# A change to a kernel

A Trainium2 kernel in raw Bass. Each change is traced through the code before it is run; then its result is given, and at the end why.

## The inputs

From the reference program:

~~~python
kernel_name = 'mk_adj_preln_d2_adj_r2_0a3ae3'
_drawn_inputs = setup_inputs
def setup_inputs(seed: int=0):
    np.random.seed(seed)
    _w = jnp.asarray
    def _rec_inputs():
        import jax
        import jax.numpy as jnp
        _gk = jax.random.key(seed)
        x = -9.806e-05 + 1 * jax.random.normal(jax.random.fold_in(_gk, 1), (4096, 64), jnp.float32)
        _a = jax.random.bernoulli(jax.random.fold_in(_gk, 2), 0.000976562, (4096, 4096))
        _a = jnp.logical_or(_a, jnp.swapaxes(_a, -1, -2))
        _a = jnp.logical_or(_a, jnp.eye(4096, dtype=bool))
        adj = _a.astype(jnp.int32)
        return (x, adj)
    x, adj = _rec_inputs()
    def _L0_gnn_setup():
        import jax, jax.numpy as jnp
        import numpy as np
        ALPHA = 0.2
        NEG_BIG = -9000000000000000.0
        key = jax.random.key(seed)
        k1, k2, k3, k4, k5 = jax.random.split(key, 5)
        N, M, F_in, F_out = (4096, 4096, 64, 64)
        item_embs = jax.random.normal(k1, (N, F_in), dtype=jnp.float32)
        entity_embs = jax.random.normal(k2, (M, F_in), dtype=jnp.float32)
        adj = jax.random.randint(k3, (N, M), 0, 2, dtype=jnp.int32)
        W = jax.random.normal(k4, (F_in, F_out), dtype=jnp.float32)
        a = jax.random.normal(k5, (2 * F_out, 1), dtype=jnp.float32)
        return {'item_embs': item_embs, 'entity_embs': entity_embs, 'adj': adj, 'W': W, 'a': a}
    _L0_gnn_all = _L0_gnn_setup()
    _L0_gnn_in = {k: v for k, v in _L0_gnn_all.items() if k in ('entity_embs', 'W', 'a')}
    del _L0_gnn_all
    def _L1_gnn_setup():
        import jax, jax.numpy as jnp
        import numpy as np
        N = 8192
        D = 64
        key = jax.random.key(seed)
        kx, ka = jax.random.split(key)
        x = jax.random.normal(kx, (N, D), dtype=jnp.float32)
        adj = jax.random.randint(ka, (N, N), 0, 2, dtype=jnp.int32)
        return {'x': x, 'adj': adj}
    _L1_gnn_all = _L1_gnn_setup()
    _L1_gnn_in = {k: v for k, v in _L1_gnn_all.items() if k in ()}
    del _L1_gnn_all
    return {'x': x, 'adj': adj, 'L0_gnn_entity_embs': _L0_gnn_in['entity_embs'], 'L0_gnn_W': _L0_gnn_in['W'], 'L0_gnn_a': _L0_gnn_in['a']}
def setup_inputs(seed=0):
    import zlib
    import numpy as np
    out = dict(_drawn_inputs(seed))
    spreads = {}
    factors = {}
    for name, (base, spread) in spreads.items():
        noise = np.random.default_rng([zlib.crc32(name.encode()), seed]).standard_normal(out[name].shape)
        drawn = base * np.exp(spread * noise) if base else spread * noise
        out[name] = jnp.asarray(drawn.astype(out[name].dtype))
    for name, factor in factors.items():
        out[name] = (out[name] * factor).astype(out[name].dtype)
    return out
~~~

## The kernel

This version passes the check below. Parts that the changes do not touch are left out, as marked.

~~~python
from contextlib import ExitStack
import concourse.bass as bass
from concourse import mybir
P = 128
F32 = mybir.dt.float32
BF16 = mybir.dt.bfloat16
# ... lines 7 to 12 stand in the diff
ALPHA = 0.2
EPS = 1e-5
HALF = 512
# ... lines 16 to 22 stand in the diff
SHIFT = 13
# ... lines 24 to 44 stand in the diff
    NP = NH // 2
    NT = M // P
    IT = N // P
    NQ = NT // 4
    first = [sum(HALVES[:b]) for b in range(NB + 1)]
    chunk0 = [f * NQ for f in first]
    NC = chunk0[NB]
    NC_STEPS = [NT * m // 2 for m in HALVES]
    start_of = [sum(NC_STEPS[:b]) for b in range(NB + 1)]
    STEPS_ALL = start_of[NB]
    def width(b):
        return HALVES[b] * HALF
# ... lines 57 to 59 left out
    def single(b):
        return HALVES[b] == 1
    def pair(b):
# ... lines 63 to 72 stand in the diff
        return max(b for b in range(NB) if chunk0[b] <= q)
    def step_of(p):
        b = block_of(p)
# ... lines 76 to 84 stand in the diff
    def read_at(b):
        return sum_at(b, NQ - 1) + 1
# ... lines 87 to 99 left out
    with ctx:
        def sb(name, shape, dt):
            return ctx.enter_context(nc.sbuf_tensor(name, shape, dt))
        def ps(name, shape, dt=F32):
# ... lines 104 to 115 stand in the diff
        enta = sb("enta", [P, NT, D + 1], F32)
        h3 = sb("h3", [P, IT, 3 * D], BF16)
        gtab = sb("gtab", [P, NT, KC], BF16)
        num = sb("num", [P, HALF], F32)
        ta = sb("ta", [P, HALF], F32)
        tm = sb("tm", [P, HALF], F32)
        rs = sb("rs", [P, HALF], F32)
        rows = sb("rows", [P, HALF], F32)
        mats = sb("mats", [P, 5, P], F32)
        eyeb = sb("eyeb", [P, P], BF16)
        onesf = sb("onesf", [P, P], F32)
# ... lines 127 to 156 stand in the diff
        pick = mats[:, 3]
        both = mats[:, 4, 0:D]
        four = mats[:, 4, D:D + 32]
        mean2 = mean.rearrange("p (s d) -> p s d", s=2)[:, :, 0]
        inv = rows[D:P]
# ... lines 162 to 196 stand in the diff
        rowp = pa[:, 3]
        def acc2(b):
            return pb[:, (2, 1)[b % 2]]
        dens = pb[:, 0]
# ... lines 201 to 203 left out
        def bank_s(i):
            return (rowp, turned)[i]
# ... lines 206 to 209 left out
        esums = pb[:, 3, 0:4 * (D + 1)]
        def bank_c(p):
            return pa[:, 1] if p == 0 else pb[:, 3]
        ld_w = sem("ld_w")
# ... lines 214 to 221 stand in the diff
        dve_chain = sem("dve_chain")
        pool_chain = sem("pool_chain")
        arep_ready = sem("arep_ready")
        wrow_ps = sem("wrow_ps")
        wrow_sb = sem("wrow_sb")
        w1_sb = sem("w1_sb")
        w8_ready = sem("w8_ready")
        m2_ready = sem("m2_ready")
        m2t_ps = sem("m2t_ps")
# ... lines 231 to 233 left out
        tb_ready = sem("tb_ready")
# ... lines 235 to 248 left out
        s8_ready = sem("s8_ready")
# ... lines 250 to 252 left out
        um_ready = sem("um_ready")
        vb_ready = sem("vb_ready")
# ... lines 255 to 261 stand in the diff
        den_sb = sem("den_sb")
        num_sb = sem("num_sb")
# ... lines 264 to 268 left out
        a_ready = sem("a_ready")
# ... lines 270 to 284 left out
        own_ready = sem("own_ready")
        piece_done = sem("piece_done")
        part_ready = sem("part_ready")
# ... lines 288 to 293 left out
        OWN = [v for v, (p, j) in enumerate(ORDER) if j // 2 == p]
        def own_at(v):
            return PIECE_AT[v] - 3
# ... lines 297 to 303 stand in the diff
            sp.dma_start(xs[:], xt).then_inc(ld_x, 16)
            for p in range(NP):
                sp.wait_ge(out_ready, p + 1)
                sp.dma_start(out[p], yp[:, p, 0:HALF]).then_inc(out_done, 16)
            sp.wait_ge(out_done, 16 * NP)
        @block.gpsimd
        def _(pool):
            g = nc.gpsimd
            steps = [0]
            def link(ins):
                steps[0] += 1
# ... lines 315 to 349 stand in the diff
            def deviations_first(p):
# ... lines 351 to 361 stand in the diff
            pool.wait_ge(esum_sb, 1)
            def third(k, dst):
                return g.tensor_tensor(dst, esp[:, 0], eyef[:, k:k + 1].to_broadcast([P, D + 1]), ALU.mult)
# ... lines 365 to 376 left out
            g.tensor_tensor(esp[:, 1], esp[:, 1], esum[:, 1], ALU.add).then_inc(esp_ready, 1)
            def deviations(b):
                pool.wait_ge(var_sb, b + 1)
                link(g.tensor_scalar(rstd[:], rstd[:], 1.0, EPS, ALU.mult, ALU.add))
                g.tensor_tensor(rstd[:], rstd[:], mhalf[:], ALU.pow).then_inc(rstd_ready, 1)
# ... lines 382 to 402 stand in the diff
                    if w < PIECES and n == own_at(w):
                        own(w)
            for w in OWN[4:6]:
                own(w)
            deviations(NP - 1)
            for w in OWN[6:]:
                own(w)
        @block.scalar
# ... lines 411 to 431 stand in the diff
            def sums_out(b):
                act.wait_ge(pv_done, start_of[b + 1])
                if single(b):
                    if b == 0:
                        act.wait_ge(esp_ready, 1)
                    sc.copy((tm, rs)[b][:], dens).then_inc(den_sb, 2)
                    sc.copy((ta, num)[b][:], acc2(b)).then_inc(num_sb, 2)
# ... lines 439 to 465 left out
            def normed_again(b):
# ... lines 467 to 469 left out
                for c in range(SUB):
                    for s in range(2):
                        k = c * 2 + s
                        e = sc.activation(hh[:, s * SUB + c], turned[:, k * D:(k + 1) * D], ACT.Copy,
                                          scale=rstd[:, k:k + 1])
                e.then_inc(hh_ready, 1)
            def highs(b):
                hh, at = natural(b)
                act.wait_ge(hh_ready, b + 1)
                sc.copy(h3[:, at, 0:D], hh).then_inc(hi_ready, 1)
            def middles(b):
                hh, at = natural(b)
                act.wait_ge(rest_ready, b + 1)
# ... lines 483 to 489 stand in the diff
                sc.activation(h0[:, p], bank_n(p), ACT.Relu).then_inc(x0_relu, 1)
# ... lines 491 to 507 left out
            sc.copy(ta[:, 0:4 * (D + 1)], esums).then_inc(esum_sb, 1)
# ... lines 509 to 523 stand in the diff
                if b >= 1 and jt == 1:
# ... lines 525 to 556 left out
        def _(dve):
            v = nc.vector
            steps = [0]
            def link(ins):
                steps[0] += 1
                ins.then_inc(dve_chain, 1)
                dve.wait_ge(dve_chain, steps[0])
            def normed(p):
                dve.wait_ge(rstd0_ps, p + 1)
                dve.wait_ge(x0_relu, p + 1)
                v.tensor_tensor(h0[:, p], h0[:, p], bank_n(p), ALU.mult).then_inc(h0_ready, 1)
            dve.wait_ge(ld_w, 32)
# ... lines 569 to 580 stand in the diff
            dve.wait_ge(lim_ps, 1)
            link(v.tensor_copy(lim[:, 0:2], turned[:, 3 * P:3 * P + 2]))
            link(v.tensor_tensor(lim[:, 2:3], lim[:, 0:1], lim[:, 1:2], ALU.add))
# ... lines 584 to 589 left out
            link(v.tensor_tensor(kq[:, 3], kq[:, 0], kq[:, 2], ALU.subtract))
            link(v.tensor_scalar(kq[:, 1], kq[:, 3], 0.5, float(STEPS), ALU.add, ALU.mult))
            link(v.tensor_scalar(kq[:, 0], kq[:, 1], ROUND, None, ALU.add))
# ... lines 593 to 608 stand in the diff
                sums = pa[:, k:k + HALVES[b]].rearrange("p k i -> p (k i)").bitcast(I32)
                dve.wait_ge(g_done, (b + 1) * NQ)
                if b >= 1:
                    dve.wait_ge(gt_ps, first[b])
                link(v.tensor_scalar(gmax[:, 0:W], sums, wk[:], None, ALU.min))
                v.scalar_tensor_tensor(out=gmax[:, 0:W], in0=sums, scalar=2.0 ** -23 / SHIFT, in1=gmax[:, 0:W],
                                       op0=ALU.mult, op1=ALU.add).then_inc(gmax_ready, 1)
            def largest(b, h):
                i = h - first[b]
                dve.wait_ge(gt_ps, h + 1)
                v.tensor_reduce(um[:, i * SUB:(i + 1) * SUB], bank_t(i).rearrange("p (c k) -> p c k", k=P),
                                X, ALU.max).then_inc(um_ready, 1)
            def shifts(b):
# ... lines 622 to 655 stand in the diff
                else:
                    dve.wait_ge(den_sb, 2 * (b + 2))
                    link(v.tensor_tensor(inv, inv, rs[D:P], ALU.add))
# ... lines 659 to 674 left out
            def normed_again(b):
# ... lines 676 to 679 left out
                v.tensor_tensor(hh.rearrange("p (s c) d -> p c s d", s=m),
                                turned.rearrange("p (c s d) -> p c s d", c=SUB, d=D)[:, :, s:s + m],
                                rstd[:].rearrange("p (c s) -> p c s", s=2)[:, :, s:s + m].unsqueeze(3).to_broadcast(
                                    [P, SUB, m, D]), ALU.mult).then_inc(hh_ready, 1)
            def rests(b):
                hh, at = natural(b)
                dve.wait_ge(hi_ready, b + 1)
                v.tensor_tensor(hh, hh, h3[:, at, 0:D], ALU.subtract).then_inc(rest_ready, 1)
            def lasts(b):
                hh, at = natural(b)
                dve.wait_ge(mid_ready, b + 1)
                v.tensor_tensor(h3[:, at, 2 * D:3 * D], hh, h3[:, at, D:2 * D], ALU.subtract).then_inc(h_ready, 1)
            def add_part(k):
# ... lines 693 to 706 stand in the diff
                W = width(b)
# ... lines 708 to 727 stand in the diff
                        inverses(b - 2)
# ... lines 729 to 742 left out
                if b + 1 < NB:
# ... lines 744 to 748 left out
                    if jt == SHIFTS[b]:
# ... lines 750 to 756 stand in the diff
            normed_again(NP - 1)
            rests(NP - 1)
            lasts(NP - 1)
            for p in range(NP):
                dve.wait_ge(piece_done, 26 + 2 * p)
                v.scalar_tensor_tensor(out=yp[:, p, 0:HALF], in0=gather(24 + 2 * p), scalar=-1.0, in1=xs[:, p],
                                       op0=ALU.add, op1=ALU.add).then_inc(out_ready, 1)
        @block.tensor
        def _(pe):
# ... lines 766 to 772 stand in the diff
                    pe.wait_ge(var0_sb, p)
                if p >= 2:
                    pe.wait_ge(vx_ready, 1)
                for c in range(SUB):
                    at = (p * SUB + c) * 2
                    mm = t.matmul(rowp[:, at:at + 2], sq0[:, p, c * P:(c + 1) * P], mean2, start=True, stop=True)
                mm.then_inc(var0_ps, 1)
            def deviation(p):
                pe.wait_ge(sd_ready, p + 1)
                pe.wait_ge(x0_relu, p + 1)
                for c in range(SUB):
                    for s in range(2):
                        k = s * SUB + c
                        mm = t.matmul(bank_n(p)[s * D:(s + 1) * D, c * P:(c + 1) * P],
# ... lines 787 to 789 left out
            def s_rows(p):
# ... lines 791 to 801 left out
                for i in range(2):
                    s = i * D
                    t.matmul(bank_s(i), w8[s:s + D], h0[s:s + D, p], start=True, stop=True).then_inc(srow_ps, 1)
            def s_cols(p):
                pe.wait_ge(h0_ready, 1 if p == 0 else NP)
                for c in range(SUB):
                    at = (p * SUB + c) * 2
                    mm = t.matmul(bank_c(p)[:, at:at + 2], h0[:, p, c * P:(c + 1) * P], w8s[:], start=True, stop=True)
                mm.then_inc(s8c_ps, 1)
# ... lines 811 to 817 stand in the diff
                    pe.wait_ge(gmax_ready, b)
# ... lines 819 to 827 stand in the diff
                i = h - first[b]
                pe.wait_ge(gmax_ready, b + 1)
                pe.wait_ge(s8_ready, 2 * (pair(b) + 1))
                if b >= 1:
                    pe.wait_ge(um_ready, first[b])
                for c in range(SUB):
                    mm = t.transpose(bank_t(i)[:, c * P:(c + 1) * P],
                                     gmax[:, i * HALF + c * P:i * HALF + (c + 1) * P], eyef)
                mm.then_inc(gt_ps, 1)
            def v_rows(b, h):
                i = h - first[b]
                pe.wait_ge(vb_ready, b + 1)
                pe.wait_ge(eyeb_ready, 1)
                pe.wait_ge(um_ready, first[b + 1])
                if b == 1:
                    pe.wait_ge(vx_ready, 1)
# ... lines 844 to 850 stand in the diff
                pe.wait_ge(esp_ready, 1)
                pe.wait_ge(lone_ready, b + 1)
                r = lone[:, cols(b)].rearrange("p (s i) -> p s i", i=HALF)
# ... lines 854 to 859 left out
            def combined():
                pe.wait_ge(den_sb, 4)
                pe.wait_ge(vx_ready, first[3])
                for s in range(2):
                    at = D + 32 * s
                    mm = t.matmul(turned[at:at + 32], four, (tm, rs)[s][:], start=True, stop=True, tile_position=(0, at))
# ... lines 866 to 882 left out
            def variance_again(b):
                pe.wait_ge(sq_ready, b + 1)
                pe.wait_ge(relu_ready, b + 1)
                for c in range(SUB):
                    mm = t.matmul(rowp[:, 2 * c:2 * c + 2], tm[:, c * P:(c + 1) * P], mean2, start=True, stop=True)
                mm.then_inc(var_ps, 1)
                for c in range(SUB):
                    mm = t.transpose(turned[:, c * P:(c + 1) * P], ta[:, c * P:(c + 1) * P], eyef)
                mm.then_inc(hn_ps, 1)
            def neighbours(v, i):
# ... lines 893 to 906 stand in the diff
                        pe.wait_ge(part_ready, VISITS.index(v - 1) + 1)
# ... lines 908 to 911 left out
                for k in range(3):
                    for s in range(2):
                        mm = t.matmul(gather(v)[s * D:(s + 1) * D, :], h3[:, jt, k * D:(k + 1) * D],
# ... lines 915 to 918 left out
                if i == SUB - 1:
                    mm.then_inc(piece_done, 1)
            def column_sums(places):
                for k in places:
                    mm = t.matmul(esums, onesf[:], enta[:, 4 * k:4 * k + 4].rearrange("p t d -> p (t d)"),
                                  start=(k == 0), stop=(k == NT // 4 - 1))
                if NT // 4 - 1 in places:
                    mm.then_inc(esum_ps, 1)
            def centred_first(p):
                if p == 3:
                    pe.wait_ge(esum_sb, 1)
# ... lines 930 to 936 stand in the diff
            pe.wait_ge(consts, 5)
            t.matmul(turned[:, 3 * P:3 * P + 2], onesf[0:2, :], d2[:], start=True, stop=True).then_inc(lim_ps, 1)
# ... lines 939 to 967 left out
            for n in range(STEPS_ALL):
# ... lines 969 to 992 left out
                if jt == 0 and b >= 2:
# ... lines 994 to 1000 stand in the diff
                for p, f in NORM.items():
# ... lines 1002 to 1008 left out
                if jt % 2 == 1:
# ... lines 1010 to 1014 left out
                    for r in range(2):
                        for s in range(2):
                            at = r * D + s * 32
                            mm = t.matmul(dens[at:at + 32, :], onesf[:, 0:32],
# ... lines 1019 to 1033 left out
def kernel(x, adj, L0_gnn_entity_embs, L0_gnn_W, L0_gnn_a):
# ... lines 1035 to 1037 left out
    N, D = x.shape
    M = adj.shape[1]
# ... lines 1040 to 1049 stand in the diff
    wt = np.asarray(L0_gnn_W).T
    side = np.arange(P) // D
    same = (side[:, None] == side[None, :]).astype(np.float32)
# ... lines 1053 to 1075 left out
~~~

## The check

Each version is built for the chip and then run in the instruction-level simulator with its race detector on. The run must end, and the outputs must be finite and agree with the reference within bounds. A version can fail by a data race, a semaphore race, a deadlock, NaN or inf, wrong values, a read of memory that it has not written, or a refusal by the build. The simulator fills memory that was never written with NaN and refuses most reads of bytes that still belong to an earlier tile. The race detector takes semaphore waits and drains, with what follows from them, as order. Queue order serves between TensorE's matmuls and transposes, except in the row-tile case below; on another engine it does not order a compute instruction's write after an earlier compute instruction's read, whatever the distance. It also counts as data races, when nothing orders them, two engines on one PSUM bank and 32-partition quadrant, reads included; two matmuls from different row tiles of one tiling mode into one bank and quadrant; and two Pool instructions in which different Q7 cores both read or both write the same 16 partitions, the cores being counted from each operand's start partition. A wait on an engine's compute instruction covers its earlier compute instructions. Most reads of SBUF or PSUM bytes last written under another tensor's name are refused, padding included.

## Change 1, to the kernel above

~~~diff
--- before.py
+++ after.py
@@ -7,6 +7,8 @@
 FP8 = mybir.dt.float8e4
 I32 = mybir.dt.int32
 U16 = mybir.dt.uint16
+U8 = mybir.dt.uint8
+I8 = mybir.dt.int8
 ALU = mybir.AluOpType
 ACT = mybir.ActivationFunctionType
 X = mybir.AxisListType.X
@@ -16,7 +18,8 @@
 SUB = HALF // P
 HALVES = (1, 1, 2, 2, 2)
 CHUNK = 2048
-RING = 24
+UNIT = 2 * CHUNK
+SLOTS = 28
 YS = 5
 KC = 32
 STEPS = 18
@@ -24,21 +27,21 @@
 BASE = 6
 ROUND = 1.5 * 2.0 ** 23
 FLOOR = 16.0
-COLUMNS = ((0, 1, 2, 3, 4, 5, 6, 7), (0, 1, 2, 3, 4, 5, 6, 7), (2, 3, 4, 5, 6, 7, 0, 1), (4, 5, 6, 7, 0, 1, 2, 3), (6, 7, 0, 1, 2, 3, 4, 5))
+EDGE = 56
+CODE = 256 - EDGE - 48
+SPAN = 46.0
+NONE = 128.0
+STEP = 8.0
 ORDER = ((1, 0), (1, 1), (0, 0), (0, 1), (2, 0), (2, 1), (2, 2), (2, 3), (3, 0), (3, 1), (3, 2), (3, 3),
          (0, 2), (0, 3), (3, 4), (3, 5), (1, 2), (1, 3),
          (0, 4), (0, 5), (1, 4), (1, 5), (2, 4), (2, 5),
          (0, 6), (0, 7), (1, 6), (1, 7), (2, 6), (2, 7), (3, 6), (3, 7))
 PIECE_AT = (49, 53, 59, 63, 70, 74, 79, 83, 88, 92, 96, 100, 104, 108, 112, 116, 120, 124)
 PIECES = len(PIECE_AT)
-DIRECT = (0, 1, 4, 5, 6, 7, 8, 9, 10, 11, 14, 15)
-LOADED = tuple(v for v in range(len(ORDER)) if v not in DIRECT)
 VISITS = (1, 3, 7)
 OPENS = (0, 2, 4, 8, 12, 16, 22)
-PART_AT = (91, 95, 123)
-EDGES = 2
-RINGED = 4
-LOAD_AT = (28, 34, 64, 68)
+PART_AT = (75, 91, 123)
+UNDER_WAY = 11
 def graph_layers(nc, adj_t, xt, ent, w_t, a_cols, eye, out, N, M, D):
     NB = len(HALVES)
     NH = N // HALF
@@ -63,10 +66,6 @@
         return first[b] // 2
     def cols(b):
         return slice(first[b] % 2 * HALF, first[b] % 2 * HALF + width(b))
-    def tile_at(b, jt):
-        return COLUMNS[b][jt // SUB] * SUB + jt % SUB
-    def place(b, j):
-        return COLUMNS[b].index(j)
     def tiles(b):
         return 4 // HALVES[b]
     def block_of(q):
@@ -76,9 +75,29 @@
         return start_of[b] + (p - chunk0[b]) * 2
     def step_past(p):
         return step_of(p) + 2
+    def unit_at(b, u):
+        return chunk0[b] // 2 + u
+    def steps_of(U):
+        b = block_of(2 * U)
+        return start_of[b] + (2 * U - chunk0[b]) * 2
+    def chunks_of(p, j):
+        if p == 0:
+            return chunk0[0] + j, chunk0[1] + j
+        return chunk0[p + 1] + 2 * j, chunk0[p + 1] + 2 * j + 1
+    NU = NC // 2
+    def last_piece(U):
+        return max(v for v, (p, j) in enumerate(ORDER) if 2 * U in chunks_of(p, j) or 2 * U + 1 in chunks_of(p, j))
+    def free_at(U):
+        v = last_piece(U)
+        return max(steps_of(U), PIECE_AT[v] + SUB if v < PIECES else STEPS_ALL)
+    free_first = sorted(range(SLOTS), key=free_at)
+    slot_of = list(range(SLOTS)) + free_first[:NU - SLOTS]
+    def chunk_at(q):
+        return slot_of[q // 2], q % 2 * CHUNK
+    def landed_of(q):
+        return slot_of[q // 2] * 2 + q % 2, 16 * (1 + (q // 2 >= SLOTS))
     def landed_at(q):
-        n = min(24, max(0, int(q * 1.27 - 14.2))) if q < 32 else 0
-        return max(n, step_past(q - RING) + 5) if q >= RING else n
+        return min(24, max(0, int(q * 1.27 - 14.2))) if q < 32 else 2 * (q - 24) + 7
     def sum_at(b, k):
         n = landed_at(chunk0[b] + (k + 1) * HALVES[b] - 1) + (b >= 3)
         return max(n, read_at(b - 1) + 2) if b >= 2 else n
@@ -104,12 +123,11 @@
             return ctx.enter_context(nc.psum_tensor(name, shape, dt))
         def sem(name):
             return ctx.enter_context(nc.semaphore(name))
-        am = sb("am", [P, RING, CHUNK], BF16)
-        edge = sb("edge", [P, EDGES, 2 * CHUNK], FP8)
-        part = sb("part", [P, len(VISITS), HALF], F32)
+        am = sb("am", [P, SLOTS, UNIT], FP8)
+        coded = sb("coded", [P, 2, UNIT], U8)
         yp = sb("yp", [P, YS, 2 * HALF], F32)
         s8b = sb("s8b", [P, 2, 2 * HALF], F32)
-        vx = sb("vx", [P, 2, 2 * HALF], BF16)
+        vx = sb("vx", [P, 2, 2 * HALF], U8)
         gmax = sb("gmax", [P, 2 * HALF], F32)
         xs = sb("xs", [P, NP, HALF], F32)
         h0 = sb("h0", [P, NP, HALF], F32)
@@ -127,30 +145,27 @@
         w8 = sb("w8", [P, P], F32)
         w8s = sb("w8s", [P, 2], F32)
         w1c = sb("w1c", [P, 1], F32)
-        krow = sb("krow", [P, KC], F32)
         wk = sb("wk", [P, 1], F32)
-        unit = sb("unit", [P, 2 * SUB], BF16)
-        wt_sb = sb("wt_sb", [D, 2 * D], F32)
+        half = sb("half", [P, 1], F32)
+        wn = sb("wn", [P, 1], F32)
         a_sb = sb("a_sb", [D, 2], F32)
-        wrow = sb("wrow", [P, D], F32)
         tcol = sb("tcol", [P, NT], F32)
         t8neg = sb("t8neg", [P, NT], F32)
         tbias = sb("tbias", [P, NT], F32)
-        kq = sb("kq", [P, 4, NT], F32)
         pw = sb("pw", [P, NT], I32)
         m2 = sb("m2", [P, 3], F32)
         r2 = sb("r2", [2, 1], F32)
         d2 = sb("d2", [2, 2], F32)
-        lim = sb("lim", [P, 10], F32)
+        lim = sb("lim", [P, 12], F32)
+        delta = sb("delta", [P, 2], F32)
         s8c = sb("s8c", [P, IT], F32)
-        esum = sb("esum", [P, 2, D + 1], F32)
         esp = sb("esp", [P, 2, D + 1], BF16)
         mhalf = sb("mhalf", [P, 2 * SUB], F32)
         rstd0 = sb("rstd0", [P, NP, 2 * SUB], F32)
         rstd = sb("rstd", [P, 2 * SUB], F32)
         um = sb("um", [P, 2 * SUB], F32)
         vq = sb("vq", [P, 4, 2 * SUB], F32)
-        vb = sb("vb", [P, 3, 2 * SUB], BF16)
+        vb = sb("vb", [P, 2 * SUB], BF16)
         eyef = mats[:, 0]
         centre = mats[:, 1]
         mean = mats[:, 2]
@@ -162,35 +177,32 @@
         lone = rows[0:3].bitcast(BF16)
         turn32 = gmax[D:P, 0:HALF]
         cols32 = turn32.rearrange("p (c k) -> p c k", k=32)[:, :, 0:1]
-        prod = am[:, 18:22].rearrange("p c n -> p (c n)").bitcast(F32)[:, 0:NT * D].rearrange(
-            "p (t d) -> p t d", d=D)
-        arep = am[0:D, 22].bitcast(F32)[:, 0:P]
+        prod = am[:, SLOTS - 2:SLOTS].rearrange("p c n -> p (c n)").bitcast(F32).rearrange("p (t d) -> p t d", d=D)
+        wt_sb = num[0:D, 0:2 * D]
+        arep = num[0:D, 2 * D:2 * D + P]
+        kq = num[:, 256:256 + 4 * NT].rearrange("p (k t) -> p k t", t=NT)
+        wrow = num[:, 384:384 + D]
+        krow = num[:, 448:448 + KC]
+        esum = rs[:, 0:2 * (D + 1)].rearrange("p (k d) -> p k d", k=2)
+        am_flat = am[:].rearrange("p u n -> p (u n)")
         sq0 = h3[:].rearrange("p t d -> p (t d)").bitcast(F32)[:, 0:NP * HALF].rearrange("p (q i) -> p q i", i=HALF)
-        def chunks_of(p, j):
+        def masks(v, i, s):
+            p, j = ORDER[v]
             if p == 0:
-                return chunk0[0] + place(0, j), chunk0[1] + place(1, j)
-            q = chunk0[p + 1] + 2 * place(p + 1, j)
-            return q, q + 1
-        def ring_chunk(u):
-            return NC - RING + u - RINGED
-        def edges(v):
-            u = LOADED.index(v)
-            if u < RINGED:
-                flat = edge[:, u % EDGES]
+                slot, at = chunk_at(chunk0[s] + j)
+                at += i * HALF
             else:
-                flat = am[:, ring_chunk(u) % RING].bitcast(FP8)
-            if ORDER[v][0] == 0:
-                return flat.rearrange("p (s t i) -> p t s i", s=2, t=SUB)
-            return flat.rearrange("p (t s i) -> p t s i", s=2, t=SUB)
-        def edges_flat(v):
-            u = LOADED.index(v)
-            flat = edge[:, u % EDGES] if u < RINGED else am[:, ring_chunk(u) % RING].bitcast(FP8)
-            return flat.rearrange("p (c n) -> p c n", c=2)
-        def masks(v, i, s):
-            if v in DIRECT:
-                at = i % 2 * 2 * HALF + s * HALF
-                return am[:, chunks_of(*ORDER[v])[i // 2] % RING, at:at + HALF]
-            return edges(v)[:, i, s]
+                slot, at = chunk_at(chunks_of(p, j)[i // 2])
+                at += i % 2 * 2 * HALF + s * HALF
+            return am[:, slot, at:at + HALF]
+        def diagonal(v):
+            p, j = ORDER[v]
+            slot, at = chunk_at(chunk0[j % 2] + j) if p == 0 else chunk_at(chunks_of(p, j)[0])
+            step = HALF + P if p == 0 else 2 * HALF + P
+            at += slot * UNIT + (j % 2 * HALF if p else 0)
+            return am_flat[:, at:at + SUB * step].rearrange("p (i k) -> p i k", k=step)[:, :, 0:P]
+        def part(k):
+            return h0[:, (0, 1, 0)[k]]
         pa = ps("pa", [P, 4, HALF])
         pb = ps("pb", [P, 4, HALF])
         turned = pa[:, 2]
@@ -214,8 +226,7 @@
         ld_eye = sem("ld_eye")
         ld_ent = sem("ld_ent")
         ld_x = sem("ld_x")
-        landed = [sem(f"landed{k}") for k in range(RING)]
-        edges_in = {v: sem(f"edges_in{v}") for v in LOADED}
+        landed = [sem(f"landed{k}") for k in range(2 * SLOTS)]
         out_done = sem("out_done")
         consts = sem("consts")
         eyeb_ready = sem("eyeb_ready")
@@ -255,7 +266,11 @@
         vrow_ps = sem("vrow_ps")
         vx_ready = sem("vx_ready")
         lone_ready = sem("lone_ready")
-        am_ready = sem("am_ready")
+        coded_ready = sem("coded_ready")
+        wn_ps = sem("wn_ps")
+        wn_sb = sem("wn_sb")
+        wn_ready = sem("wn_ready")
+        part_added = sem("part_added")
         y_made = sem("y_made")
         exp_done = sem("exp_done")
         pv_done = sem("pv_done")
@@ -297,7 +312,7 @@
         block = ctx.enter_context(nc.Block())
         @block.sync
         def _(sp):
-            sp.dma_start(wt_sb[:], w_t).then_inc(ld_w, 16)
+            sp.dma_start(wt_sb, w_t).then_inc(ld_w, 16)
             sp.dma_start(a_sb[:], a_cols).then_inc(ld_w, 16)
             sp.dma_start(enta[:], ent).then_inc(ld_ent, 16)
             sp.dma_start(mats[:], eye).then_inc(ld_eye, 16)
@@ -315,35 +330,34 @@
                 ins.then_inc(pool_chain, 1)
                 pool.wait_ge(pool_chain, steps[0])
             def load(q):
-                if q == 18:
+                if q // 2 == SLOTS - 2:
                     pool.wait_ge(m2_ready, 1)
-                if q == 22:
-                    pool.wait_ge(wrow_ps, 1)
-                if q >= RING:
-                    pool.wait_ge(y_made, step_past(q - RING))
-                pool.dma_start(am[:, q % RING], adj_t[q]).then_inc(landed[q % RING], 16)
-            def load_edges(u):
-                v = LOADED[u]
-                if u >= RINGED:
-                    pool.wait_ge(y_made, step_past(ring_chunk(u)))
-                elif u >= EDGES:
-                    pool.wait_ge(piece_done, LOADED[u - EDGES] + 1)
-                q, r = chunks_of(*ORDER[v])
-                pool.dma_start(edges_flat(v), adj_t[q:r + 1:r - q].rearrange("c p n -> p c n")).then_inc(edges_in[v], 16)
-            g.iota(krow[:], [[1, KC]], base=0, channel_multiplier=0,
+                if q >= UNDER_WAY:
+                    k, n = landed_of(q - UNDER_WAY)
+                    pool.wait_ge(landed[k], n)
+                if q // 2 >= SLOTS:
+                    U = slot_of[q // 2]
+                    pool.wait_ge(coded_ready, U + 1)
+                    pool.wait_ge(piece_done, last_piece(U) + 1)
+                slot, at = chunk_at(q)
+                pool.dma_start(am[:, slot, at:at + CHUNK], adj_t[q]).then_inc(landed[landed_of(q)[0]], 16)
+            g.iota(krow, [[1, KC]], base=0, channel_multiplier=0,
                    allow_small_or_imprecise_dtypes=True).then_inc(consts, 1)
             for k in range(P // KC):
                 link(g.iota(wk[k * KC:(k + 1) * KC], [[0, 1]], base=1, channel_multiplier=1,
                             allow_small_or_imprecise_dtypes=True))
             g.tensor_scalar(wk[:], wk[:], float(STEPS), 0.0, ALU.mult, ALU.add).then_inc(consts, 1)
             g.memset(onesf[:], 1.0).then_inc(consts, 1)
-            g.memset(unit[:], 1.0).then_inc(consts, 1)
+            g.memset(half[:], 0.5).then_inc(consts, 1)
             g.memset(mhalf[:], -0.5).then_inc(consts, 1)
             pool.wait_ge(consts, 5)
             for q in range(4):
                 load(q)
             pool.wait_ge(w1_sb, 1)
             g.tensor_tensor(w8[:], onesf[:], w1c[:].to_broadcast([P, P]), ALU.mult).then_inc(w8_ready, 1)
+            pool.wait_ge(wn_sb, 1)
+            link(g.tensor_tensor(wn[:], wn[:], half[:], ALU.pow))
+            g.tensor_scalar(wn[:], wn[:], 1.001 * D ** 0.5, 0.0, ALU.mult, ALU.add).then_inc(wn_ready, 1)
             pool.wait_ge(ld_eye, 16)
             link(g.tensor_tensor(w8s[:], w1c[:].to_broadcast([P, 2]), mean2, ALU.mult))
             g.tensor_scalar(w8s[:], w8s[:], float(D), 0.0, ALU.mult, ALU.add).then_inc(w8_ready, 1)
@@ -351,11 +365,11 @@
                 pool.wait_ge(var0_sb, p + 1)
                 link(g.tensor_scalar(rstd0[:, p], rstd0[:, p], 1.0, EPS, ALU.mult, ALU.add))
                 g.tensor_tensor(rstd0[:, p], rstd0[:, p], mhalf[:], ALU.pow).then_inc(sd_ready, 1)
-            for q in range(4, 18):
+            for q in range(4, UNDER_WAY):
                 load(q)
             deviations_first(0)
             deviations_first(1)
-            for q in range(18, RING):
+            for q in range(UNDER_WAY, 24):
                 load(q)
             deviations_first(2)
             deviations_first(3)
@@ -382,21 +396,20 @@
             def own(w):
                 p, j = ORDER[w]
                 pool.wait_ge(eyeb_ready, 1)
-                pool.wait_ge(edges_in[w], 16)
-                for i in range(SUB):
-                    e = edges(w)[:, i, j % 2, i * P:(i + 1) * P]
-                    g.tensor_tensor(e, e, eyeb[:], ALU.add, saturate=False).then_inc(own_ready, 1)
-            def edges_at(u):
-                return step_past(ring_chunk(u)) if u >= RINGED else LOAD_AT[u]
-            q, u = RING, 0
+                pool.wait_ge(coded_ready, chunks_of(p, j)[j % 2 if p == 0 else 0] // 2 + 1)
+                e = diagonal(w)
+                g.tensor_tensor(e, e, eyeb[:].unsqueeze(1).to_broadcast([P, SUB, P]), ALU.add,
+                                saturate=False).then_inc(own_ready, 1)
+            def load_step(q):
+                if q // 2 < SLOTS:
+                    return max(0, int((q - 24) * 1.4))
+                return free_at(slot_of[q // 2])
+            q = 24
             for n in range(STEPS_ALL):
                 b, jt = block_at(n)
-                while q < NC and step_past(q - RING) <= n:
+                while q < NC and load_step(q) <= n:
                     load(q)
                     q += 1
-                while u < len(LOADED) and edges_at(u) <= n:
-                    load_edges(u)
-                    u += 1
                 if b >= 2 and jt == FIN[b - 2]["vs"] + 1:
                     deviations(b - 2)
                 for w in OWN:
@@ -411,21 +424,26 @@
         def _(act):
             sc = nc.scalar
             act.wait_ge(wrow_ps, 1)
-            sc.copy(wrow[:], turned[:, 0:D]).then_inc(wrow_sb, 1)
+            sc.copy(wrow, turned[:, 0:D]).then_inc(wrow_sb, 1)
             sc.activation(w1c[:], turned[:, D:D + 1], ACT.Copy, scale=1 - ALPHA).then_inc(w1_sb, 1)
+            act.wait_ge(wn_ps, 1)
+            sc.copy(wn[:], turned[:, D:D + 1]).then_inc(wn_sb, 1)
             act.wait_ge(ld_eye, 16)
             sc.copy(eyeb[:], eyef).then_inc(eyeb_ready, 1)
             def s_rows(p):
+                if p == 0:
+                    act.wait_ge(tb_ready, 1)
                 if p >= 2:
                     act.wait_ge(y_made, start_of[p])
                 for i in range(2):
                     act.wait_ge(srow_ps, 2 * p + i + 1)
-                    sc.copy(s8b[:, p % 2, i * HALF:(i + 1) * HALF], bank_s(i)).then_inc(s8_ready, 1)
+                    sc.activation(s8b[:, p % 2, i * HALF:(i + 1) * HALF], bank_s(i), ACT.Copy,
+                                  scale=delta[:, 1:2]).then_inc(s8_ready, 1)
             def v_rows(b, h):
                 i = h - first[b]
                 act.wait_ge(vrow_ps, h + 1)
                 if b >= 3 and i == 0:
-                    act.wait_ge(am_ready, chunk0[b - 1])
+                    act.wait_ge(coded_ready, chunk0[b - 1] // 2)
                     act.wait_ge(lone_ready, b - 1)
                 at = h % 2 * HALF
                 sc.copy(vx[:, pair(b) % 2, at:at + HALF], bank_s(i)).then_inc(vx_ready, 1)
@@ -483,7 +501,10 @@
                 sc.copy(h3[:, at, D:2 * D], hh).then_inc(mid_ready, 1)
             def move_out(k):
                 act.wait_ge(piece_done, VISITS[k] + 1)
-                sc.copy(part[:, k], pb[:, 3]).then_inc(part_ready, 1)
+                act.wait_ge(a_ready, (1, 2, 2)[k])
+                if k == 2:
+                    act.wait_ge(part_added, 1)
+                sc.copy(part(k), pb[:, 3]).then_inc(part_ready, 1)
             def squares_first(p):
                 act.wait_ge(x0_ps, p + 1)
                 sc.activation(sq0[:, p], bank_n(p), ACT.Square).then_inc(x0_sq, 1)
@@ -509,15 +530,14 @@
             for p in range(2, NP):
                 squares_first(p)
                 variances_first(p)
-            act.wait_ge(tb_ready, 1)
             for n in range(STEPS_ALL):
                 b, jt = block_at(n)
                 act.wait_ge(y_made, n + 1)
                 m = 2 // HALVES[b]
                 for r in range(m):
                     y = yp[:, n % YS, r * HALF:r * HALF + width(b)]
-                    at = tile_at(b, jt * m + r)
-                    e = sc.activation(y, y, ACT.Exp, bias=tbias[:, at:at + 1])
+                    at = jt * m + r
+                    e = sc.activation(y, y, ACT.Exp, bias=tbias[:, at:at + 1], scale=delta[:, 0:1])
                 e.then_inc(exp_done, 1)
                 if n == COLS_AT[-1] + 1:
                     s_cols(range(1, NP))
@@ -569,12 +589,11 @@
             v.tensor_copy(arep, a_sb[:, 1:2].to_broadcast([D, P])).then_inc(arep_ready, 1)
             dve.wait_ge(wrow_sb, 1)
             dve.wait_ge(ld_ent, 16)
-            link(v.tensor_tensor(prod, enta[:, :, 0:D], wrow[:].unsqueeze(1).to_broadcast([P, NT, D]), ALU.mult))
+            link(v.tensor_tensor(prod, enta[:, :, 0:D], wrow.unsqueeze(1).to_broadcast([P, NT, D]), ALU.mult))
             link(v.tensor_reduce(tcol[:], prod, X, ALU.add))
             v.tensor_reduce(m2[:, 0:1], tcol[:], X, ALU.max)
             link(v.tensor_reduce(m2[:, 2:3], tcol[:], X, ALU.min))
             v.tensor_scalar(m2[:, 1:2], m2[:, 2:3], -1.0, None, ALU.mult).then_inc(m2_ready, 1)
-            v.tensor_scalar(t8neg[:], tcol[:], ALPHA - 1.0, None, ALU.mult)
             dve.wait_ge(m2t_ps, 1)
             link(v.tensor_reduce(r2[:], turned[0:2, 2 * P:3 * P], X, ALU.max))
             v.tensor_scalar(d2[:], eyef[0:2, 0:2], r2[:], None, ALU.mult).then_inc(d2_ready, 1)
@@ -593,16 +612,27 @@
             link(v.tensor_scalar(kq[:, 1], kq[:, 0], ROUND, None, ALU.subtract))
             v.tensor_scalar(pw[:], kq[:, 1], SHIFT * 2.0 ** 23, BASE * 2.0 ** 23, ALU.mult, ALU.add)
             dve.wait_ge(consts, 5)
-            link(v.tensor_tensor(gtab[:], krow[:].unsqueeze(1).to_broadcast([P, NT, KC]),
+            link(v.tensor_tensor(gtab[:], krow.unsqueeze(1).to_broadcast([P, NT, KC]),
                                  kq[:, 2].unsqueeze(2).to_broadcast([P, NT, KC]), ALU.is_equal))
             v.tensor_tensor(gtab[:], gtab[:], pw[:].bitcast(F32).unsqueeze(2).to_broadcast([P, NT, KC]),
                             ALU.mult).then_inc(gtab_ready, 1)
             link(v.tensor_scalar(lim[:, 5:6], lim[:, 2:3], 1.0 / ((KC - 1.0) * STEPS), None, ALU.mult))
             link(v.tensor_scalar(lim[:, 6:7], lim[:, 5:6], -1.5 * STEPS + 0.5 - BASE / SHIFT + 0.05, None, ALU.mult))
             link(v.tensor_tensor(lim[:, 7:8], lim[:, 6:7], lim[:, 1:2], ALU.subtract))
-            link(v.tensor_scalar(lim[:, 8:9], lim[:, 7:8], -ALPHA, 0.0, ALU.mult, ALU.max))
-            link(v.tensor_scalar(lim[:, 9:10], lim[:, 8:9], FLOOR, None, ALU.add))
-            v.tensor_scalar(tbias[:], tcol[:], lim[:, 9:10], None, ALU.add).then_inc(tb_ready, 1)
+            link(v.tensor_scalar(lim[:, 8:9], lim[:, 0:1], ALPHA, lim[:, 0:1], ALU.mult, ALU.max))
+            dve.wait_ge(wn_ready, 1)
+            link(v.tensor_tensor(lim[:, 9:10], lim[:, 8:9], wn[:], ALU.add))
+            link(v.tensor_scalar(lim[:, 10:11], lim[:, 7:8], -ALPHA, lim[:, 9:10], ALU.mult, ALU.add))
+            link(v.tensor_scalar(lim[:, 10:11], lim[:, 10:11], 1.0 / SPAN, STEP, ALU.mult, ALU.max))
+            link(v.tensor_scalar(delta[:, 0:1].bitcast(I32), lim[:, 10:11].bitcast(I32), 0x7F800000, None,
+                                 ALU.bitwise_and))
+            link(v.tensor_scalar(delta[:, 0:1], delta[:, 0:1], 2.0, None, ALU.mult))
+            link(v.reciprocal(delta[:, 1:2], delta[:, 0:1]))
+            link(v.tensor_scalar(lim[:, 10:11], delta[:, 0:1], 48.0, lim[:, 9:10], ALU.mult, ALU.subtract))
+            link(v.tensor_scalar(lim[:, 11:12], lim[:, 9:10], delta[:, 1:2], CODE - NONE, ALU.mult, ALU.add))
+            link(v.tensor_scalar(lim[:, 8:9], delta[:, 1:2], -1.0, None, ALU.mult))
+            v.tensor_scalar(t8neg[:], tcol[:], ALPHA - 1.0, delta[:, 1:2], ALU.mult, ALU.mult)
+            v.tensor_scalar(tbias[:], tcol[:], lim[:, 10:11], None, ALU.add).then_inc(tb_ready, 1)
             def read_sums(b):
                 W = width(b)
                 k = first[b] % 2
@@ -622,34 +652,31 @@
                 s = HALVES[b] * SUB
                 dve.wait_ge(um_ready, first[b + 1])
                 dve.wait_ge(s_col, 1 if pair(b) == 0 else 2)
-                v.tensor_scalar(vq[:, 3, 0:s], um[:, 0:s], STEPS / 2.0, -3e38, ALU.is_ge, ALU.mult)
                 link(v.tensor_scalar(vq[:, 0, 0:s], um[:, 0:s], lim[:, 5:6], lim[:, 7:8], ALU.mult, ALU.add))
                 link(v.tensor_tensor(vq[:, 1, 0:s], vq[:, 0, 0:s], s8c[:, first[b] * SUB:first[b + 1] * SUB], ALU.add))
                 link(v.scalar_tensor_tensor(out=vq[:, 2, 0:s], in0=vq[:, 0, 0:s], scalar=ALPHA, in1=vq[:, 1, 0:s],
                                             op0=ALU.mult, op1=ALU.max))
-                link(v.tensor_scalar(vb[:, 0, 0:s], vq[:, 2, 0:s], -1.0, lim[:, 9:10], ALU.mult, ALU.subtract))
-                link(v.scalar_tensor_tensor(out=vb[:, 1, 0:s], in0=vq[:, 3, 0:s], scalar=-8.0, in1=vb[:, 0, 0:s],
-                                            op0=ALU.add, op1=ALU.max))
+                link(v.tensor_scalar(vq[:, 1, 0:s], vq[:, 2, 0:s], lim[:, 8:9], lim[:, 11:12], ALU.mult, ALU.add))
+                link(v.scalar_tensor_tensor(out=vq[:, 0, 0:s], in0=um[:, 0:s], scalar=STEPS / 2.0, in1=vq[:, 1, 0:s],
+                                            op0=ALU.is_ge, op1=ALU.mult))
                 if b >= 1:
                     dve.wait_ge(vrow_ps, first[b])
-                v.tensor_tensor(vb[:, 2, 0:s].bitcast(U16), vb[:, 1, 0:s].bitcast(U16),
-                                unit[:, 0:s].bitcast(U16), ALU.bitwise_xor).then_inc(vb_ready, 1)
-            def put_shift(b, c):
-                q = chunk0[b] + c
-                if c == 0:
+                v.tensor_scalar(vb[:, 0:s], vq[:, 0, 0:s], NONE, None, ALU.add).then_inc(vb_ready, 1)
+            def put_codes(b, u):
+                U = unit_at(b, u)
+                if u == 0:
                     dve.wait_ge(vx_ready, first[b + 1])
-                for w in DIRECT:
-                    if q in chunks_of(*ORDER[w]):
-                        dve.wait_ge(piece_done, w + 1)
-                at = am[:, q % RING:q % RING + 2].bitcast(U16).rearrange("p c (t i) -> p (c t) i", t=tiles(b))
-                v.tensor_tensor(at, at, vx[:, pair(b) % 2, cols(b)].bitcast(U16).unsqueeze(1).to_broadcast(
-                    [P, 2 * tiles(b), width(b)]), ALU.bitwise_xor).then_inc(am_ready, 2)
+                t = 2 * tiles(b)
+                v.tensor_tensor(coded[:, U % 2].bitcast(U16).rearrange("p (t i) -> p t i", t=t),
+                                am[:, slot_of[U]].bitcast(U16).rearrange("p (t i) -> p t i", t=t),
+                                vx[:, pair(b) % 2, cols(b)].bitcast(U16).unsqueeze(1).to_broadcast(
+                                    [P, t, width(b) // 2]), ALU.add).then_inc(coded_ready, 1)
             def lone_rows(b):
                 dve.wait_ge(vx_ready, first[b + 1])
                 if b >= 2:
                     dve.wait_ge(pv_done, start_of[b - 1] + LONE_AT + 2)
-                v.tensor_scalar(lone[:, cols(b)], vx[0:3, pair(b) % 2, cols(b)], -2.0 ** 126 * (1 - 2.0 ** -9), None,
-                                ALU.is_le).then_inc(lone_ready, 1)
+                v.tensor_scalar(lone[:, cols(b)], vx[0:3, pair(b) % 2, cols(b)], NONE, None,
+                                ALU.is_equal).then_inc(lone_ready, 1)
             def inverses(b):
                 if b == 0:
                     dve.wait_ge(inv_in, 1)
@@ -693,14 +720,14 @@
                 p = ORDER[VISITS[k]][0]
                 dve.wait_ge(part_ready, k + 1)
                 dve.wait_ge(xc_ps, unit_of(2 * p + 1))
-                return v.tensor_tensor(xs[:, p], xs[:, p], part[:, k], ALU.add)
+                v.tensor_tensor(xs[:, p], xs[:, p], part(k), ALU.add).then_inc(part_added, 1)
             normed(0)
             normed(1)
             dve.wait_ge(eyeb_ready, 1)
             read_sums(0)
             largest(0, 0)
             shifts(0)
-            put_shift(0, 0)
+            put_codes(0, 0)
             lone_rows(0)
             for n in range(STEPS_ALL):
                 b, jt = block_at(n)
@@ -708,20 +735,20 @@
                 c = jt // 2
                 if jt == 0:
                     dve.wait_ge(s8_ready, 2 * (pair(b) + 1))
-                if jt % 2 == 0:
-                    dve.wait_ge(am_ready, chunk0[b] + c + 1)
+                if jt % SUB == 0:
+                    dve.wait_ge(coded_ready, unit_at(b, c // 2) + 1)
                 if n >= YS:
                     dve.wait_ge(pv_done, n - YS + 1)
                 m = 2 // HALVES[b]
                 for r in range(m):
-                    at = tile_at(b, jt * m + r)
-                    e = jt % 2 * 2 * HALF + r * HALF
+                    at = jt * m + r
+                    e = jt % SUB * 2 * HALF + r * HALF
                     y = v.scalar_tensor_tensor(out=yp[:, n % YS, r * HALF:r * HALF + W], in0=s8b[:, pair(b) % 2, cols(b)],
-                                               scalar=t8neg[:, at:at + 1], in1=am[:, (chunk0[b] + c) % RING, e:e + W],
+                                               scalar=t8neg[:, at:at + 1], in1=coded[:, unit_at(b, c // 2) % 2, e:e + W].bitcast(I8),
                                                op0=ALU.max, op1=ALU.add)
                 y.then_inc(y_made, 1)
                 if jt % SUB == SUB - 1 and c + 1 < HALVES[b] * NQ:
-                    put_shift(b, c + 1)
+                    put_codes(b, c // 2 + 1)
                 if b >= 2:
                     f = FIN[b - 2]
                     if jt == f["inv"]:
@@ -750,7 +777,7 @@
                         shifts(b + 1)
                     if n + 1 == start_of[b + 1]:
                         lone_rows(b + 1)
-                        put_shift(b + 1, 0)
+                        put_codes(b + 1, 0)
             inverses(NP - 1)
             weighted(NP - 1)
             rows_on(NP - 1)
@@ -766,7 +793,9 @@
             t = nc.tensor
             pe.wait_ge(arep_ready, 1)
             t.matmul(turned[:, 0:D], arep, wt_sb[:, 0:D], start=True, stop=True)
-            t.matmul(turned[:, D:D + 1], wt_sb[:], a_sb[:, 0:1], start=True, stop=True).then_inc(wrow_ps, 1)
+            t.matmul(turned[:, D:D + 1], wt_sb, a_sb[:, 0:1], start=True, stop=True).then_inc(wrow_ps, 1)
+            pe.wait_ge(w8_ready, 1)
+            t.matmul(turned[:, D:D + 1], w8[0:D], w1c[0:D], start=True, stop=True).then_inc(wn_ps, 1)
             def variance(p):
                 pe.wait_ge(x0_sq, p + 1)
                 if p >= 1:
@@ -811,7 +840,7 @@
             def biggest(b, k):
                 m, T, W = HALVES[b], tiles(b), width(b)
                 for q in range(chunk0[b] + k * m, chunk0[b] + (k + 1) * m):
-                    pe.wait_ge(landed[q % RING], 16 * (q // RING + 1))
+                    pe.wait_ge(landed[landed_of(q)[0]], landed_of(q)[1])
                 if b == 1 and k == 0:
                     pe.wait_ge(s_col, 1)
                 if b >= 2 and k == 0:
@@ -819,9 +848,10 @@
                 for i in range(m):
                     for g in range(4):
                         jt = 4 * k + g
-                        at = jt % T * W + i * HALF
-                        mm = t.matmul(pa[g * KC:(g + 1) * KC, first[b] % 2 + i], gtab[:, tile_at(b, jt)],
-                                      am[:, (chunk0[b] + jt // T) % RING, at:at + HALF],
+                        slot, at = chunk_at(chunk0[b] + jt // T)
+                        at += jt % T * W + i * HALF
+                        mm = t.matmul(pa[g * KC:(g + 1) * KC, first[b] % 2 + i], gtab[:, jt],
+                                      am[:, slot, at:at + HALF],
                                       start=(k == 0), stop=(k == NQ - 1), tile_position=(0, g * KC))
                 mm.then_inc(g_done, 1)
             def turn(b, h):
@@ -844,7 +874,7 @@
                     pe.wait_ge(var0_sb, NP)
                 for c in range(SUB):
                     k = i * SUB + c
-                    mm = t.matmul(bank_s(i)[:, c * P:(c + 1) * P], vb[:, 2, k:k + 1].to_broadcast([P, P]), eyeb[:],
+                    mm = t.matmul(bank_s(i)[:, c * P:(c + 1) * P], vb[:, k:k + 1].to_broadcast([P, P]), eyeb[:],
                                   start=True, stop=True)
                 mm.then_inc(vrow_ps, 1)
             def lone_rows(b):
@@ -893,14 +923,11 @@
                 p, j = ORDER[v]
                 jt = j * SUB + i
                 if i == 0:
-                    if v in DIRECT:
-                        for q in chunks_of(p, j):
-                            pe.wait_ge(landed[q % RING], 16 * (q // RING + 1))
-                    else:
-                        pe.wait_ge(edges_in[v], 16)
+                    for q in chunks_of(p, j):
+                        pe.wait_ge(landed[landed_of(q)[0]], landed_of(q)[1])
                     pe.wait_ge(h_ready, unit_of(j))
                     if v in OWN:
-                        pe.wait_ge(own_ready, (OWN.index(v) + 1) * SUB)
+                        pe.wait_ge(own_ready, OWN.index(v) + 1)
                     if v == 0:
                         pe.wait_ge(s_col, 2)
                     elif v - 1 in VISITS:
@@ -930,7 +957,7 @@
                 t.matmul(bank_n(p), centre, xs[:, p], start=True, stop=True).then_inc(x0_ps, 1)
             pe.wait_ge(ld_eye, 16)
             pe.wait_ge(wrow_sb, 1)
-            pe.wait_ge(w1_sb, 1)
+            pe.wait_ge(wn_sb, 1)
             pe.wait_ge(m2_ready, 1)
             t.transpose(turned[0:2, 2 * P:3 * P], m2[:, 0:2], eyef).then_inc(m2t_ps, 1)
             pe.wait_ge(d2_ready, 1)
@@ -994,7 +1021,7 @@
                     pe.wait_ge(num_sb, 2 * (b - 1))
                 final = n + 1 == start_of[b + 1]
                 for s in range(2):
-                    at = tile_at(b, 2 * jt + s if single(b) else jt)
+                    at = 2 * jt + s if single(b) else jt
                     t.matmul(acc2(b)[s * D:(s + 1) * D, :], enta[:, at, 0:D],
                              yp[:, n % YS, s * HALF:(s + 1) * HALF],
                              start=(jt == 0), stop=final, tile_position=(0, s * D))
@@ -1040,10 +1067,9 @@
     NT, NP = M // P, N // HALF // 2
     parts = []
     r = 0
-    for m, order in zip(HALVES, COLUMNS):
+    for m in HALVES:
         t = 4 // m
-        a = np.asarray(adj)[r:r + m * HALF].reshape(m * HALF, M // HALF, HALF)[:, list(order)]
-        a = a.reshape(m * HALF, NT // t, t, P).transpose(1, 3, 2, 0)
+        a = np.asarray(adj)[r:r + m * HALF].reshape(m * HALF, NT // t, t, P).transpose(1, 3, 2, 0)
         parts.append(a.reshape(NT // t, P, CHUNK))
         r += m * HALF
     e = np.ascontiguousarray(np.asarray(L0_gnn_entity_embs).reshape(NT, P, D).transpose(1, 0, 2))
~~~

### Trace

1. Hunks in order.
   - Constants: `RING` becomes `SLOTS = 28` units of 4096 bytes. `COLUMNS`, `DIRECT` and `LOADED` go; code constants arrive.
   - Index helpers: `slot_of`, `chunk_at`, `landed_of`.
   - SBUF: `am` is FP8, `coded` is U8, `vx` is U8, `edge` and `part` go. `wt_sb`, `arep`, `kq`, `wrow`, `krow` move into `num`; `esum` moves into `rs`; `part(k)` moves into `h0`.
   - Semaphores: 56 `landed`; `coded_ready`, `wn_*`, `part_added`.
   - Pool: throttled loads, reloads, `wn`, one-instruction `own`.
   - ACT: `wn` copy, scaled `s8b`, scaled Exp, U8 `vx`, new waits in `move_out`.
   - DVE: `delta`, integer shifts, `put_codes`, `add_part`.
   - PE: norm matmul on `turned[:, D:D+1]`, FP8 masks, new waits.
   - Host: column order dropped.

2. Space in bytes per partition. `am` 114688, `coded` 8192, `yp` 20480, `s8b` 8192, `vx` 2048, `gmax` 4096, `xs` 8192, `h0` 8192, `enta` 8320, `h3` 12288, `gtab` 2048, five row buffers 10240, `mats` 2560, `eyeb` 256, `onesf` 512: 210304. `w8` and the small tensors, each padded to 32, add about 2208, giving 212512. The limit is about 212,800. It fits, by about 300 bytes.

3. Slot map. `chunk0 = [0,8,16,32,48,64]`, `start_of = [0,16,32,64,96,128]`, NU = 32. `free_at`: U8 (piece 0) 53, U9 (piece 1) 57, U0 and U4 (piece 3) 67, U16 74. So units 28 to 31 take slots 8, 9, 0, 4. Could a reload overwrite live data? `pool.wait_ge(coded_ready, U + 1)` covers the DVE read. `piece_done, last_piece(U) + 1` covers PE: for slot 0 the value is 4, and pieces 2 and 3 are the only users of units 0 and 4. The sum matmuls precede the codes through `g_done`. Nothing live is lost.

4. Semaphore race on `landed`? A reused semaphore goes from 16 to 32. Waits for 16 sit in `biggest`, in `neighbours` and on Pool. All precede the `piece_done` or the Pool instruction that the reload follows. Pool's throttle wait reaches only q - 11 ≤ 52, a first use. None found.

5. Deadlock among Pool, PE and DVE? Pool loads 56 at n = 53 and waits for `piece_done` 1 (piece 0 at steps 49 to 52). `own` for piece 2 is at 56. Loads 58 and 59 at 57 wait for 2; `own` for piece 3 is at 60. Loads 60 to 63 at 67 wait for 4, and that piece ends at 66. PE wants chunk 56 at 71 and 63 at 85 or later. Each wait looks backwards.

6. `prod` fills slots 26 and 27: 8192 bytes, 2048 floats, NT·D. `load(52)` waits for `m2_ready`, and 53 to 55 follow it on Pool. Closed.

7. `coded` has two units. Does DVE overwrite bytes still being read by its own earlier instruction? `put_codes` for unit k+1 is issued after step 4m+3, and unit k-1 was last read at step 4m-1. `pv_done` rises by 2, so its wait for 4m-1 at step 4m+3 needs 4m, which covers steps through 4m-1. Besides, at step 4m `dve.wait_ge(coded_ready, ...)` waits for the put issued after the read of 4m-1, and a wait covers the engine's earlier instructions. At a block edge jt = 0 takes the same wait. Closed.

8. Who fills `coded` before the first read? `put_codes(0, 0)` writes all 4096 bytes; `g_done` orders the DMA before it. The in-place XOR is gone, so the removed `piece_done` waits of `put_shift` have nothing to guard.

9. `vx` reuse. b = 3 waits for `coded_ready` 8 (blocks 0 and 1 coded) and `lone_ready` 2; b = 4 waits for 16. These cover the pair's earlier readers.

10. Arithmetic. FP8 1.0 is 0x38 = 56 = `EDGE`. CODE is 152. A shift byte is 152 + (M - v)/δ, at most 152 + 46. With an edge it stays at or below 254, so no carry crosses in the U16 add; the values are below 2^24, so the fp32 add is exact, as the Trainium skill's VectorE page says. As I8 an edge is -48 + x, and `tbias` adds 48δ - M, which leaves -v. A non-edge is 56δ lower against at most about 46δ of spread; with δ ≥ 16 Exp underflows to 0. bf16 spacing between 128 and 256 is 1, so `vb` is integral. Rounding a row's shift by δ/2 cancels in the softmax.

11. `delta` masks the exponent of `lim[:, 10:11]` and doubles it, so δ exceeds range/46. The immediate 0x7F800000 is 255·2^23, exact as a float also; the raw-bit rule treats immediates as patterns. How the builder encodes it is not printed. The `lim` reuses (8, 10) all go through `link`.

12. `wn`. PE waits for `w8_ready` 1; Pool made w8 after `w1_sb`, which follows both ACT reads of `turned`. The matmul gives Σw1c² over 64 rows. ACT copies it, Pool takes the root, DVE waits for `wn_ready`. PE's next use of `turned` waits for `wn_sb`. No cycle: Pool's second `w8_ready` comes later. ACT's new early `tb_ready` wait depends on DVE setup, whose printed waits need no later ACT work.

13. Overlays. `num` views occupy 0:128, 128:256, 256:384, 384:448, 448:480, disjoint, written and read as `num`. `num` is overwritten at block 1's sums, after `gtab` was made. `esum` in `rs` is read before `esp_ready`, which ACT awaited at b = 0.

14. `part(k)` in `h0`. `move_out` waits for `a_ready` 1, 2, 2, and the third also for `part_added` 1, made at step 75 before piece 7 ends near 87. What `a_ready` signals, and whether `natural` uses `h0`, stand in omitted lines. `add_part` no longer returns its instruction; its caller is omitted.

15. `own`. Diagonal step 640 for p = 0, 1152 otherwise; last element at 512 + 3·1152 + 128 = 4096, inside the unit. It waits for `coded_ready` of the right unit (piece 3: chunk 9, unit 4, value 5), and `own_ready` counts one per piece on both sides. Start partition 0 keeps cores apart.

16. Weighing: no printed line yields a fault. The riskiest new access is DVE's rewrite of `coded[:, U % 2]`, closed by the `coded_ready` wait at `jt % SUB == 0`. Remaining risks are the tight space and the omitted users of `h0` and `add_part`. The forecast is a pass.

Verdict before the run: it passes the check (chance of passing: 73 in 100).

### Result

The version passed the check. It also gave the right result on a Trainium2 chip.

## Why change 1 passed

A near version failed with a data race:

~~~text
PsumBankConflict: PSUM bank conflict (core 0): PE WRITE(pa) and the earlier Activation READ(pa) both use PSUM bank 2, partitions 0-31, and nothing orders them: the earlier instruction is Activation instruction #3 and engine PE is only synchronized with Activation instructions through #2.
Prior Instruction I-313 : ACT TensorCopy wait:S[wn_ps]>=1 out=[dt.float32@wn_set:[[1, 128], [1, 1]]] in=[dt.float32@pa_set+1088:[[2048, 128], [1, 1]]]  update:S[wn_sb]++1
[cut]
~~~

From that version to this one:

~~~diff
--- before.py
+++ after.py
@@ -958,5 +958,5 @@
             pe.wait_ge(ld_eye, 16)
             pe.wait_ge(wrow_sb, 1)
-            pe.wait_ge(w1_sb, 1)
+            pe.wait_ge(wn_sb, 1)
             pe.wait_ge(m2_ready, 1)
             t.transpose(turned[0:2, 2 * P:3 * P], m2[:, 0:2], eyef).then_inc(m2t_ps, 1)
~~~

The easiest place to break was bank 2 of `pa`, which `turned` names. The change adds a matmul into `turned[:, D:D+1]` and the ACT read `sc.copy(wn[:], turned[:, D:D+1]).then_inc(wn_sb, 1)`. PE later writes the same bank with `t.transpose(turned[0:2, 2 * P:3 * P], ...)`, at other columns. The line that keeps this right is `pe.wait_ge(wn_sb, 1)` before that transpose.

The near version had `pe.wait_ge(w1_sb, 1)` there. ACT's first three instructions are the `wrow` copy, the `w1c` activation and the `wn` copy. `w1_sb` covers two of them, and so does `w8_ready`. The printed `m2_ready` chain goes through `wrow_sb` and never through `wn_sb`.

The message agrees: PE is "only synchronized with Activation instructions through #2", and the unordered read is #3, the copy waiting on `wn_ps` at `pa_set+1088` (1024 + 64, bank 2). The PE writer is not named; it is likely this transpose, whose rows 0-1 lie in partitions 0-31.

The deciding rule is that two engines may not touch one PSUM bank and quadrant unordered, whatever the columns. It comes from the message and from the Trainium skill's PSUM page, which calls the collision a hardware error. The near version on a chip: not run.

The trace in hindsight. The forecast was right. Step 12 decided it: "PE's next use of `turned` waits for `wn_sb`" is exactly the line that the near version lacks, though step 16 ranked the `coded` rewrite as riskier.

Step 5 is false in "PE wants chunk 56 at 71". `sum_at` takes the last chunk of the pair, 57: 2 * (57 - 24) + 7 = 73, plus 1 for `b >= 3`, gives 74, so the margin is larger.

Step 14 rested on left-out lines for `a_ready`, `natural` and the caller of `add_part`, and step 13 on unseen users of `num` and `rs`. The pass settles these for the check, as well as step 11's doubt about the immediate and the tight space in step 2; the right chip result agrees.

To carry over. When a change adds another engine's read of a PSUM bank during setup, check that the next TensorE write to that bank and quadrant is ordered after that read, by a wait on its own semaphore or on one from which its completion follows, because a wait that reaches only an earlier read of the same engine does not cover it.
